# A change to a kernel

A Trainium2 kernel in raw Bass. Each change is traced through the code before it is run; then its result is given, and at the end why.

## The inputs

The reference program's inputs, by name, type and shape:

~~~text
x: float32 [64, 32, 256]
ctx_1024: float32 [64, 257, 256]
L0_xattn_Wq: float32 [256, 256]
L0_xattn_bq: float32 [256]
L0_xattn_Wk: float32 [256, 256]
L0_xattn_bk: float32 [256]
L0_xattn_Wv: float32 [256, 256]
L0_xattn_bv: float32 [256]
L0_xattn_Wo: float32 [256, 256]
L0_xattn_bo: float32 [256]
L0_attn_W_attn: float32 [768, 256]
L0_attn_b_attn: float32 [768]
L0_attn_W_proj: float32 [256, 256]
L0_attn_b_proj: float32 [256]
L0_ffn_router_w: float32 [8, 256]
L0_ffn_router_b: float32 [8]
L0_ffn_expert_w: float32 [8, 256, 256]
L0_ffn_expert_b: float32 [8, 256]
~~~

## The kernel

This version passes the check below. Parts that the changes do not touch are left out, as marked.

~~~python
from contextlib import ExitStack
import concourse.bass as bass
from concourse import mybir
F32 = mybir.dt.float32
BF16 = mybir.dt.bfloat16
I32 = mybir.dt.int32
ALU = mybir.AluOpType
ACT = mybir.ActivationFunctionType
AX = mybir.AxisListType
P = 128
B, LQ, D = 64, 32, 256
LK = 257
LM = 256
H, DH = 16, 16
E = 8
NC = D // P
G = 4
NG = B // G
T = 4
ROWS = G * T
W = LK + 1
SCALE = 0.25
EPS = 1e-5
SHIFT = 8.0
# ... lines 25 to 31 stand in the diff
    def __init__(self, i, c, per=4):
        self.i, self.c, self.per = i, c, per
        self.n, self.half = i * per + c, i * (per // 2) + c // 2
    def plus(self, d):
        return Tile(self.i, self.c + d, self.per)
    def from_two(self):
        return not (isinstance(self.n, int) and self.c < 2)
def normalise(nc, block, x_sb, ident, x_nt, sbuf, psum, sem):
    stats = sbuf("ln_stats", [P, NG, 6])
    mv = sbuf("ln_mv", [P, NG, 2])
    var, inv, root = sbuf("ln_var", [P, NG]), sbuf("ln_inv", [P, NG]), sbuf("ln_root", [P, NG])
    x_n = sbuf("ln_x", [P, 2, D])
    turned_ps = psum("ln_ps", [P, 2, 512])
    stats_made, inv_made, root_made = sem("ln_stats_made"), sem("ln_inv_made"), sem("ln_root_made")
    normed, turned, kept = sem("ln_normed"), sem("ln_turned"), sem("ln_kept")
    dve_ln = sem("dve_ln")
    def vector(dve):
# ... lines 49 to 57 left out
        v.tensor_scalar(var[:, :], mv[:, :, 1], EPS, None, ALU.add).then_inc(dve_ln, 1)
        dve.wait_ge(dve_ln, 3)
        v.reciprocal(inv[:, :], var[:, :]).then_inc(inv_made, 1)
        dve.wait_ge(root_made, 1)
        dve.wait_ge(inv_made, 1)
        v.tensor_tensor(inv[:, :], root[:, :], root[:, :], ALU.mult).then_inc(dve_ln, 1)
        dve.wait_ge(dve_ln, 4)
        v.tensor_tensor(inv[:, :], inv[:, :], var[:, :], ALU.mult).then_inc(dve_ln, 1)
        dve.wait_ge(dve_ln, 5)
        v.tensor_scalar(inv[:, :], inv[:, :], -0.5, 1.5, ALU.mult, ALU.add).then_inc(dve_ln, 1)
        dve.wait_ge(dve_ln, 6)
        v.tensor_tensor(root[:, :], root[:, :], inv[:, :], ALU.mult).then_inc(dve_ln, 1)
# ... lines 70 to 75 left out
    def scalar(act):
        act.wait_ge(inv_made, 1)
        nc.scalar.activation(root[:, :], inv[:, :], ACT.Sqrt).then_inc(root_made, 1)
# ... lines 79 to 91 left out
def queries(nc, a, x_sb, ident, quad_mask, wk, wv, wo, bk, q_t, vl_dram, row):
    with ExitStack() as ctx:
        sb = lambda name, shape, dt=F32: ctx.enter_context(nc.sbuf_tensor(name, shape, dt))
        sem = lambda name: ctx.enter_context(nc.semaphore(name))
# ... lines 96 to 101 left out
        last = sb("last", [P, NC, B])
# ... lines 103 to 111 left out
        with nc.Block() as block:
            ln_vector, ln_scalar, ln_tensor, ln_kept = normalise(nc, block, x_sb, ident, x_nt, sb, ps, sem)
            @block.sync
            def _(sp):
# ... lines 116 to 118 left out
                for t, name in ((wq, "wq"), (wk, "wk"), (wv, "wv"), (wo, "wo"), (bq, "bq"), (bk, "bk"), (bv, "bv"),
                                (bo, "bo"), (last, "ctx_last")):
# ... lines 121 to 130 left out
            def _(dve):
# ... lines 132 to 135 left out
                for c in range(NC):
                    ins = nc.vector.tensor_copy(bv_b[:, c, :], bv[:, c:c + 1].to_broadcast([P, P]))
# ... lines 138 to 146 left out
                nc.vector.tensor_tensor(x_sb[:, :, :], x_sb[:, :, :], row[:, :].unsqueeze(1).to_broadcast([P, NG, D]),
                                        ALU.add).then_inc(row_added, 1)
# ... lines 149 to 159 left out
            def _(pe):
# ... lines 161 to 163 left out
                for c in range(NC):
                    mm = nc.tensor.matmul(last_ps[:, 0:D], last[:, c, :], wv[:, c, :], start=(c == 0), stop=(c == NC - 1))
# ... lines 166 to 179 left out
def build(nc, a, out):
    with ExitStack() as kernel_ctx:
        keep = lambda name, shape, dt=F32: kernel_ctx.enter_context(nc.sbuf_tensor(name, shape, dt))
# ... lines 183 to 185 left out
        ok = keep("ok", [P, ROWS])
        flag = keep("flag", [1, 1], I32)
        cross_attention(nc, a, x_sb, ident, quad_mask, ok, flag)
        attention_and_experts(nc, a, x_sb, ident, quad_mask, out)
def cross_attention(nc, a, x_sb, ident, quad_mask, ok, flag):
    with ExitStack() as ctx:
        sb = lambda name, shape, dt=F32: ctx.enter_context(nc.sbuf_tensor(name, shape, dt))
        sem = lambda name: ctx.enter_context(nc.semaphore(name))
# ... lines 194 to 201 left out
        fast_cross_attention(nc, a, x_sb, ident, quad_mask, ok, wk, wv, wo, bk, q_t, vl_dram)
        raise_flag(nc, ident, ok, flag)
        general_cross_attention(nc, a, x_sb, ident, quad_mask, flag, wk, wv, wo, bk, q_t, vl_dram, row)
def fast_cross_attention(nc, a, x_sb, ident, quad_mask, ok, wk, wv, wo, bk, q_t, vl_dram):
    with ExitStack() as ctx:
        sb = lambda name, shape, dt=F32: ctx.enter_context(nc.sbuf_tensor(name, shape, dt))
        sem = lambda name: ctx.enter_context(nc.semaphore(name))
        ctx_sb = sb("ctx_sb", [P, 2, G, NC, LK])
        k_t = sb("k_t", [P, 2, NC, W])
        q_bd = sb("q_bd", [P, 2, NC, P])
        v_sb = sb("v_sb", [P, 4, G, 2, D])
        s_sb = sb("s_sb", [P, 4, G, T, W])
        sh_sb = sb("sh_sb", [P, 2, G, T, W])
        a_t = sb("a_t", [P, 2, 2, T * P])
        al_t = sb("al_t", [T, 2, P])
        vl = sb("vl", [T, 2, G, D])
        om = sb("om", [P, 2, NC, T, LQ])
        pair_sum = sb("pair_sum", [P, NC, 2, LQ])
        o_sb = sb("o_sb", [P, 2, NC * P])
# ... lines 221 to 226 stand in the diff
        top_sum, above, per_mean, lin = small("top_sum"), small("above"), small("per_mean"), small("lin")
        tau = small("tau")
        low = small("low")
        total, ratio, inv = small("total"), small("ratio"), small("inv")
        count = small("count")
        step_ = small("step_")
        neg4, inv4 = small("neg4", 2), small("inv4", 2)
        f4, d4 = small("f4"), small("d4")
        neg5 = small("neg5", 2)
        weight_sum = small("weight_sum", 2)
        off = small("off")
        ps = lambda name, shape: ctx.enter_context(nc.psum_tensor(name, shape, F32))
        k_ps = ps("k_ps", [P, 2, 512])
        v_ps = ps("v_ps", [P, 512])
        s_ps = ps("s_ps", [P, 2, 512])
        t_ps = ps("t_ps", [P, 1024])
        o_ps = ps("o_ps", [P, 512])
        ctx_in = [sem("ctx_in0"), sem("ctx_in1")]
        vl_in = [sem("vl_in0"), sem("vl_in1")]
        k_made, k_kept = sem("k_made"), sem("k_kept")
        v_made, v_kept = sem("v_made"), sem("v_kept")
        s_made, s_kept, sh_kept = sem("s_made"), sem("s_kept"), sem("sh_kept")
        bd_made = sem("bd_made")
        tau4_made, f4_made, tau5_made = sem("tau4_made"), sem("f4_made"), sem("tau5_made")
        weights_made, a_turned, a_kept = sem("weights_made"), sem("a_turned"), sem("a_kept")
        o_made, o_copied, o_masked = sem("o_made"), sem("o_copied"), sem("o_masked")
        o_paired, o_kept = sem("o_paired"), sem("o_kept")
# ... lines 254 to 260 stand in the diff
                peeled(c)
            with e.Fori(0, (NG - 4) // 4) as i:
                for c in range(3, 7):
                    step(Tile(i, c), True, True, True, True, True)
            for c in range(NG - 1, NG + 3):
                peeled(c)
        with nc.Block() as block:
            @block.sync
            def _(sp):
                def load_ctx(g):
                    sp.dma_start(ctx_sb[:, g.c % 2], a["ctx_t"][bass.ds(g.n, 1)].rearrange("o p b c l -> (o p) b c l")
                                 ).then_inc(ctx_in[g.c % 2], 16)
                def load_vl(g):
                    with nc.allow_non_contiguous_dma(reason="one row of 1 KiB for each quad"):
                        sp.dma_start(vl[:, g.c % 2], vl_dram[bass.ds(g.n * G, G)].rearrange("b t n -> t b n")
                                     ).then_inc(vl_in[g.c % 2], 16)
                def reload_ctx(g):
# ... lines 278 to 295 left out
            def _(pool):
                def block_diagonal(n, par, first):
                    if not first:
                        pool.wait_ge(s_made, n * 2 - 2)
                    qv = q_t[:, :, bass.ds(n * LQ, LQ)].unsqueeze(2).to_broadcast([P, NC, T, LQ])
                    mv = quad_mask[:, :].unsqueeze(1).unsqueeze(3).to_broadcast([P, NC, T, LQ])
                    nc.gpsimd.tensor_tensor(q_bd[:, par].rearrange("p c (j q) -> p c j q", j=T), qv, mv,
                                            ALU.mult).then_inc(bd_made, 1)
                def gather_output(g, b):
                    n = g.n * G + b
                    pool.wait_ge(o_copied, n + 1)
                    mv = quad_mask[:, :].unsqueeze(1).unsqueeze(3).to_broadcast([P, NC, T, LQ])
# ... lines 308 to 310 left out
                    nc.gpsimd.tensor_tensor(pair_sum[:, :, :, :], om[:, b % 2, :, 0:2, :], om[:, b % 2, :, 2:4, :],
                                            ALU.add).then_inc(o_paired, 1)
# ... lines 313 to 315 left out
                    nc.gpsimd.tensor_tensor(o_t[:, g.c % 2, :, b * LQ:(b + 1) * LQ], pair_sum[:, :, 0, :], pair_sum[:, :, 1, :],
                                            ALU.add).then_inc(o_kept, 1)
                    pool.wait_ge(o_kept, n + 1)
                def residual(g):
                    pool.wait_ge(y_copied, g.n + 1)
                    xt = x_sb[:, bass.ds(g.n, 1), :].rearrange("p o d -> p (o d)")
                    nc.gpsimd.tensor_tensor(xt, y_sb[:, :], xt, ALU.add).then_inc(y_kept, 1)
                def step(k, loads, search, refines, outputs, projects):
                    nxt, old = k.plus(1), k.plus(-2)
                    for b in range(G):
                        if loads:
                            block_diagonal(nxt.n * G + b, b % 2, nxt.c == 0 and b < 2)
                        if outputs:
# ... lines 329 to 333 left out
            def _(pe):
                def keys(g, b):
# ... lines 336 to 338 left out
                    for m in range(NC):
                        if not (g.c == 0 and b == 0):
                            pe.wait_ge(k_kept, n * 2 + (m - 1))
                        for c in range(NC):
                            mm = nc.tensor.matmul(k_ps[:, m, 0:LK], wk[:, c, m * P:(m + 1) * P],
# ... lines 344 to 354 left out
                def scores(g, b, pair):
# ... lines 356 to 358 left out
                    if not (g.c == 0 and b == 0 and pair == 0):
                        pe.wait_ge(sh_kept, n * 2 + pair)
                    for u in range(2):
                        h = slice(64 * u, 64 * u + 64)
                        mm = nc.tensor.matmul(s_ps[:, u, 0:W], q_bd[h, b % 2, pair, :], k_t[h, b % 2, pair, :],
                                              start=True, stop=True)
                    mm.then_inc(s_made, 1)
                def turn(g, b):
# ... lines 367 to 373 left out
                    for t in range(T):
                        for j in range(2):
                            nc.tensor.transpose(t_ps[:, (j * T + t) * P:(j * T + t + 1) * P],
                                                s_sb[:, g.c % 4, b, t, j * P:(j + 1) * P], ident[:, :])
                    nc.tensor.transpose(o_ps[0:T, D:D + P], s_sb[:, g.c % 4, b, :, LM], ident[:, :]
# ... lines 379 to 395 left out
                def project(g, outputs):
                    pe.wait_ge(o_kept, g.n * G + G)
                    pe.wait_ge(o_copied, g.n * G + G)
                    if outputs:
# ... lines 400 to 404 left out
                def step(k, loads, search, refines, outputs, projects):
                    nxt, old = k.plus(1), k.plus(-2)
                    for b in range(G):
                        if loads:
                            keys(nxt, b)
                        if b and loads:
                            scores(nxt, b - 1, 1)
                        if b == 0 and search:
                            scores(k, G - 1, 1)
                        if outputs:
                            turn(old, b)
                        if loads:
                            values(nxt, b)
                        if b == 0 and projects:
                            project(k.plus(-3), outputs)
                        if outputs:
                            output(old, b)
                        if loads:
                            scores(nxt, b, 0)
                steps(pe, step)
            @block.scalar
            def _(act):
                def keep_keys(g, b):
                    n = g.n * G + b
                    for m in range(NC):
# ... lines 430 to 432 left out
                        nc.scalar.activation(k_t[:, b % 2, m, 0:LK], k_ps[:, m, 0:LK], ACT.Identity, bias=bk[:, m:m + 1],
                                             accum_out=k_t[:, b % 2, m, LK:W]).then_inc(k_kept, 1)
                def keep_values(g, b):
                    n = g.n * G + b
                    act.wait_ge(v_made, n + 1)
                    if b == 0 and not (g.c < 4 and isinstance(g.n, int)):
                        act.wait_ge(o_made, g.n * G - 12)
                    nc.scalar.activation(v_sb[:, g.c % 4, b].rearrange("p j n -> p (j n)"), v_ps[:, :], ACT.Copy
                                         ).then_inc(v_kept, 1)
                def keep_output(g, b):
                    n = g.n * G + b
                    act.wait_ge(o_made, n + 1)
                    if not (g.c == 0 and b < 2):
                        act.wait_ge(o_masked, n - 1)
                    nc.scalar.activation(o_sb[:, b % 2, :], o_ps[:, 0:D], ACT.Copy).then_inc(o_copied, 1)
                def keep_projected(g, outputs):
                    act.wait_ge(y_made, g.n + 1)
                    if outputs:
                        act.wait_ge(o_made, g.n * G + G + 1)
                    if not g.c == 0:
                        act.wait_ge(y_kept, g.n)
                    nc.scalar.activation(y_sb[:, :], o_ps[:, D:2 * D], ACT.Copy).then_inc(y_copied, 1)
# ... lines 455 to 470 stand in the diff
                    if b == 0:
                        act.wait_ge(tau5_made, g.n + 1)
                    for t in range(T):
                        row, r = s_sb[:, g.c % 4, b, t, 0:LK], b * T + t
                        ins = nc.scalar.activation(row, row, ACT.Relu, bias=neg5[:, g.c % 2, r:r + 1],
                                                   accum_out=weight_sum[:, g.c % 2, r:r + 1])
                    ins.then_inc(weights_made, 1)
                def keep_turned(g, b):
                    n = g.n * G + b
                    act.wait_ge(a_turned, n + 1)
                    if not (g.c == 0 and b < 2):
                        act.wait_ge(o_made, n - 1)
                    nc.scalar.activation(al_t[:, b % 2, :], o_ps[0:T, D:D + P], ACT.Copy)
                    nc.scalar.activation(a_t[:, b % 2].rearrange("p j n -> p (j n)"), t_ps[:, :], ACT.Copy
                                         ).then_inc(a_kept, 1)
                def step(k, loads, search, refines, outputs, projects):
                    nxt, last, old = k.plus(1), k.plus(-1), k.plus(-2)
                    for b in range(G):
                        if loads:
                            keep_keys(nxt, b)
                        if b and loads:
                            keep_scores(nxt, b - 1, 1)
                        if b == 0 and search:
# ... lines 494 to 511 stand in the diff
            @block.vector
            def _(dve):
                class Chain:
                    def __init__(self, semaphore, per):
                        self.sem, self.per = semaphore, per
                    def start(self, g):
                        self.g, self.n = g, 0
                    def __call__(self, ins, meanwhile=None):
                        self.n += 1
                        ins.then_inc(self.sem, 1)
                        if meanwhile:
                            meanwhile()
                        dve.wait_ge(self.sem, self.g.n * self.per + self.n)
                    def post(self, ins):
                        self.n += 1
                        ins.then_inc(self.sem, 1)
                    def settle(self, open_=0):
# ... lines 529 to 535 stand in the diff
                        if r % T == 0:
                            dve.wait_ge(s_kept, (g.n * G + r // T) * 2 + 2)
                            dve.sem_inc(dve_waited, 1)
                        ins = v.max(top[:, r, :], s_sb[:, g.c % 4, r // T, r % T, 0:LK])
                        if r == ROWS - 1:
                            ins.then_inc(top_made, 1)
                def first_guess(g):
                    guess.start(g)
                    eighth, largest_ = top[:, :, 7], top[:, :, 0]
                    sums = s_sb[:, g.c % 4, :, :, LK].rearrange("p b t -> p (b t)")
                    guess(v.tensor_reduce(top_sum[:, 0, :], top[:, :, :], AX.X, ALU.add))
                    guess(v.scalar_tensor_tensor(above[:, 0, :], eighth, -8.0, top_sum[:, 0, :], ALU.mult, ALU.add))
                    guess(v.tensor_scalar(low[:, 0, :], top_sum[:, 0, :], 8 * SHIFT - 1, 0.125, ALU.add, ALU.mult))
                    guess(v.scalar_tensor_tensor(low[:, 0, :], largest_, SHIFT - 1, low[:, 0, :], ALU.add, ALU.max))
                    guess(v.scalar_tensor_tensor(per_mean[:, 0, :].rearrange("p (b t) -> p b t", t=T), s_sb[:, g.c % 4, :, :, LK], -1.0 / LK,
                                                 eighth.rearrange("p (b t) -> p b t", t=T), ALU.mult, ALU.add))
                    guess(v.tensor_scalar(lin[:, 0, :], per_mean[:, 0, :], GUESS[3], GUESS[1], ALU.mult, ALU.add))
                    guess(v.tensor_tensor(lin[:, 0, :], lin[:, 0, :], above[:, 0, :], ALU.mult))
                    guess(v.scalar_tensor_tensor(lin[:, 0, :], per_mean[:, 0, :], GUESS[2], lin[:, 0, :], ALU.mult, ALU.add))
                    guess(v.scalar_tensor_tensor(tau[:, 0, :], lin[:, 0, :], GUESS[0] + SHIFT, eighth, ALU.add, ALU.add))
                    guess.end()
                def sums_above(g, t):
                    for r in range(ROWS):
                        row = sh_sb[:, g.c % 2, r // T, r % T, 0:LK]
                        if r >= JUNK:
                            newton.settle(JUNK - 1)
                        newton.post(v.scalar_tensor_tensor(junk_v[:, r % JUNK, :], row, t[:, 0, r:r + 1], row, ALU.is_gt,
                                                           ALU.mult, accum_out=total[:, 0, r:r + 1]))
                    newton.settle()
                def newton_round(t, fast, inverse, meanwhile):
                    other = lambda j: lambda: meanwhile(j)
                    newton(v.reciprocal(inv[:, 0, :], t[:, 0, :]), other(0))
                    newton(v.tensor_tensor(ratio[:, 0, :], total[:, 0, :], inv[:, 0, :], ALU.mult), other(1))
                    newton(v.tensor_scalar(count[:, 0, :], ratio[:, 0, :], -0.45, ROUND, ALU.add, ALU.add), other(2))
                    newton(v.tensor_scalar(count[:, 0, :], count[:, 0, :], -ROUND, 1.0, ALU.add, ALU.max), other(3))
                    newton(v.reciprocal(inverse, count[:, 0, :]), other(4))
                    newton(v.scalar_tensor_tensor(ratio[:, 0, :], total[:, 0, :], -1.0, inverse, ALU.add, ALU.mult), other(5))
                    newton(v.tensor_tensor(low[:, 0, :], low[:, 0, :], ratio[:, 0, :], ALU.max), other(6))
                    if fast:
                        newton(v.tensor_tensor(step_[:, 0, :], ratio[:, 0, :], tau[:, 0, :], ALU.subtract), other(7))
                        newton(v.scalar_tensor_tensor(inv[:, 0, :], step_[:, 0, :], 0.25, count[:, 0, :], ALU.mult, ALU.mult))
                        newton(v.tensor_tensor(inv[:, 0, :], inv[:, 0, :], step_[:, 0, :], ALU.mult))
                        newton(v.tensor_tensor(inv[:, 0, :], inv[:, 0, :], ratio[:, 0, :], ALU.add))
                        newton(v.tensor_tensor(tau[:, 0, :], inv[:, 0, :], low[:, 0, :], ALU.max))
                def check_sums(g):
                    dve.wait_ge(weights_made, g.n * G + G)
                    result.start(g)
# ... lines 583 to 590 stand in the diff
                def step(k, loads, search, refines, outputs, projects):
                    nxt, last, old = k.plus(1), k.plus(-1), k.plus(-2)
                    if search:
                        largest(k, range(3 * T, ROWS))
                        dve.wait_ge(top_made, k.n + 1)
                        first_guess(k)
                        newton.start(k)
# ... lines 598 to 609 stand in the diff
                        newton_round(low, False, inv4[:, k.c % 2, :], lambda j: largest(nxt, (T + j,)) if loads and j < T else None)
                        v.tensor_scalar(neg4[:, k.c % 2, :], low[:, 0, :], -1.0, SHIFT, ALU.mult, ALU.add).then_inc(tau4_made, 1)
                        newton.end()
                    elif loads:
                        largest(nxt, range(T, 2 * T))
                    if outputs:
# ... lines 616 to 622 stand in the diff
    with ExitStack() as ctx:
        sb = lambda name, shape, dt=F32: ctx.enter_context(nc.sbuf_tensor(name, shape, dt))
        sem = lambda name: ctx.enter_context(nc.semaphore(name))
        least, least_all = sb("least", [P, 1]), sb("least_all", [1, 1])
        turned = ctx.enter_context(nc.psum_tensor("flag_ps", [P, 512], F32))
        least_made, flag_turned, flag_made = sem("least_made"), sem("flag_turned"), sem("flag_made")
        with nc.Block() as block:
            @block.vector
            def _(dve):
                nc.vector.tensor_reduce(least[:, :], ok[:, :], AX.X, ALU.min).then_inc(least_made, 1)
                dve.wait_ge(flag_turned, 1)
                nc.vector.tensor_reduce(least_all[:, :], turned[0:1, 0:P], AX.X, ALU.min).then_inc(flag_made, 1)
                dve.wait_ge(flag_made, 1)
                nc.vector.tensor_copy(flag[:, :], least_all[:, :]).then_inc(flag_made, 1)
                dve.wait_ge(flag_made, 2)
            @block.tensor
            def _(pe):
# ... lines 640 to 642 left out
def general_cross_attention(nc, a, x_sb, ident, quad_mask, flag, wk, wv, wo, bk, q_t, vl_dram, row):
    with ExitStack() as ctx:
        sb = lambda name, shape, dt=F32: ctx.enter_context(nc.sbuf_tensor(name, shape, dt))
        sem = lambda name: ctx.enter_context(nc.semaphore(name))
        ps = lambda name, shape: ctx.enter_context(nc.psum_tensor(name, shape, F32))
        ctx_sb = sb("g_ctx", [P, G, NC, LK])
        vl = sb("g_vl", [T, G, D])
        k_t = sb("g_k", [P, NC, LK])
        q_bd = sb("g_bd", [P, NC, P])
        v_sb = sb("g_v", [P, 2, D])
        s_sb = sb("g_s", [P, T, LK])
        zeros = sb("g_zeros", [P, LK])
        junk = sb("g_junk", [P, 2, T, LK])
        low, excess, count, inv, neg = (sb(f"g_{n}", [P, T]) for n in ("low", "excess", "count", "inv", "neg"))
# ... lines 657 to 669 left out
        v_made, v_kept, newton, stepped, w_made, turned, a_kept = (sem(f"g_{n}") for n in (
            "v_made", "v_kept", "newton", "stepped", "w_made", "turned", "a_kept"))
        o_made, o_masked, o_kept, y_made, y_kept = (sem(f"g_{n}") for n in ("o_made", "o_masked", "o_kept", "y_made", "y_kept"))
        START, EACH = 3, 4
        with nc.Block() as block:
# ... lines 675 to 690 left out
            def _(pool):
                with needed(pool):
                    with pool.Fori(0, B) as n:
                        pool.wait_ge(s_made, n)
                        qv = q_t[:, :, bass.ds(n * LQ, LQ)].unsqueeze(2).to_broadcast([P, NC, T, LQ])
                        mv = quad_mask[:, :].unsqueeze(1).unsqueeze(3).to_broadcast([P, NC, T, LQ])
# ... lines 697 to 700 left out
            def _(pe):
                with needed(pe):
                    with pe.Fori(0, NG) as g:
                        pe.wait_ge(loaded, g * 16 + 16)
                        pe.wait_ge(vl_loaded, g * 16 + 16)
                        for b in range(G):
                            n = g * G + b
                            pe.wait_ge(v_kept, n)
                            for m in range(NC):
                                for c in range(NC):
                                    mm = nc.tensor.matmul(kv_ps[:, m, 0:LK], wk[:, c, m * P:(m + 1) * P], ctx_sb[:, b, c, :],
# ... lines 712 to 716 left out
                            for t in range(T):
                                h = slice(64 * (t % 2), 64 * (t % 2) + 64)
                                mm = nc.tensor.matmul(s_ps[:, t, 0:LK], q_bd[h, t // 2, :], k_t[h, t // 2, :],
# ... lines 720 to 729 left out
                            for t in range(T):
                                for j in range(2):
                                    nc.tensor.transpose(t_ps[:, j, t * P:(t + 1) * P], s_sb[:, t, j * P:(j + 1) * P], ident[:, :])
                            nc.tensor.transpose(o_ps[0:T, D:D + P], s_sb[:, :, LM], ident[:, :]).then_inc(turned, 1)
# ... lines 734 to 752 left out
            def _(act):
                with needed(act):
                    with act.Fori(0, B) as n:
                        act.wait_ge(k_made, n + 1)
                        for m in range(NC):
                            ins = nc.scalar.activation(k_t[:, m, :], kv_ps[:, m, 0:LK], ACT.Identity, bias=bk[:, m:m + 1])
                        ins.then_inc(k_kept, 1)
                        act.wait_ge(s_made, n + 1)
                        nc.scalar.activation(s_sb[:, :, :], s_ps[:, :, 0:LK], ACT.Copy).then_inc(s_kept, 1)
# ... lines 762 to 768 left out
            def _(dve):
                v = nc.vector
                with needed(dve):
# ... lines 772 to 774 left out
                    v.tensor_tensor(x_sb[:, :, :], x_sb[:, :, :], row[:, :].unsqueeze(1).to_broadcast([P, NG, D]), ALU.add
                                    ).then_inc(row_added, 1)
                    dve.wait_ge(row_added, 1)
                    with dve.Fori(0, NG) as g:
                        for b in range(G):
# ... lines 780 to 782 left out
                            v.tensor_reduce(low[:, :], s_sb[:, :, :], AX.X, ALU.max).then_inc(newton, 1)
                            dve.wait_ge(newton, done + 1)
                            v.tensor_scalar(low[:, :], low[:, :], -1.0, None, ALU.add).then_inc(newton, 1)
                            dve.wait_ge(newton, done + 2)
                            dve.sem_inc(dve_waited, 1)
                            with dve.Fori(0, SLOW_STEPS) as k:
                                at = done + k * EACH + 2
                                for t in range(T):
                                    v.scalar_tensor_tensor(junk[:, 0, t, :], s_sb[:, t, :], low[:, t:t + 1], zeros[:, :],
                                                           ALU.subtract, ALU.max, accum_out=excess[:, t:t + 1])
                                    ins = v.tensor_scalar(junk[:, 1, t, :], s_sb[:, t, :], low[:, t:t + 1], None, ALU.is_gt,
                                                          ALU.add, accum_out=count[:, t:t + 1])
                                ins.then_inc(newton, 1)
                                dve.wait_ge(newton, at + 1)
                                v.tensor_scalar(count[:, :], count[:, :], 1.0, None, ALU.max).then_inc(newton, 1)
                                dve.wait_ge(newton, at + 2)
                                v.reciprocal(inv[:, :], count[:, :]).then_inc(newton, 1)
                                dve.wait_ge(newton, at + 3)
                                v.scalar_tensor_tensor(inv[:, :], excess[:, :], -1.0, inv[:, :], ALU.add, ALU.mult
                                                       ).then_inc(newton, 1)
                                dve.wait_ge(newton, at + 4)
                                v.scalar_tensor_tensor(low[:, :], inv[:, :], 0.0, low[:, :], ALU.max, ALU.add
                                                       ).then_inc(stepped, 1)
                                dve.wait_ge(stepped, n * SLOW_STEPS + k + 1)
                            v.tensor_scalar(neg[:, :], low[:, :], -1.0, None, ALU.mult).then_inc(newton, 1)
                            dve.wait_ge(newton, done + START + EACH * SLOW_STEPS)
                            for t in range(T):
                                ins = v.tensor_scalar(s_sb[:, t, :], s_sb[:, t, :], neg[:, t:t + 1], 0.0, ALU.add, ALU.max)
# ... lines 811 to 813 left out
                            mv = quad_mask[:, :].unsqueeze(1).unsqueeze(3).to_broadcast([P, NC, T, LQ])
                            v.tensor_tensor(om[:, :, :, :], ov, mv, ALU.mult).then_inc(o_masked, 1)
                            dve.wait_ge(o_masked, n + 1)
                            v.tensor_reduce(o_t[:, :, b * LQ:(b + 1) * LQ], om[:, :, :, :].rearrange("p c j q -> p c q j"),
                                            AX.X, ALU.add).then_inc(o_kept, 1)
# ... lines 819 to 821 left out
                        v.tensor_tensor(xt, y_ps[:, 0:D], xt, ALU.add).then_inc(y_kept, 1)
                        dve.wait_ge(y_kept, g + 1)
                dve.nop()
def attention_and_experts(nc, a, x_sb, ident, quad_mask, out):
    with ExitStack() as ctx:
        sb = lambda name, shape, dt=F32: ctx.enter_context(nc.sbuf_tensor(name, shape, dt))
        sem = lambda name: ctx.enter_context(nc.semaphore(name))
# ... lines 829 to 849 left out
        s_sb = sb("s_s", [P, 2, T * G, LQ])
        top, den, inv = sb("s_top", [P, T * G]), sb("s_den", [P, T * G]), sb("s_inv", [P, T * G])
# ... lines 852 to 893 left out
        def head_mask(n):
            return quad_mask[:, :].unsqueeze(1).unsqueeze(3).to_broadcast([P, n, T, LQ])
        with nc.Block() as block:
# ... lines 897 to 911 left out
            def _(pool):
# ... lines 913 to 920 left out
                def block_diagonal(g):
                    pool.wait_ge(qk_kept, g.n + 1)
                    if g.from_two():
                        pool.wait_ge(s_made, g.n - 1)
                    for c in range(NC):
                        qv = q_t[:, g.c % 2, c, :].rearrange("p (b q) -> p b q", b=G).unsqueeze(2).to_broadcast([P, G, T, LQ])
                        ins = nc.gpsimd.tensor_tensor(q_bd[:, g.c % 2, c].rearrange("p b (j q) -> p b j q", j=T), qv,
                                                      head_mask(G), ALU.mult)
                    ins.then_inc(bd_made, 1)
                def residual_input(g):
                    if g.from_two():
# ... lines 932 to 935 left out
                    nc.gpsimd.tensor_tensor(xr[:, g.c % 2, :], xt, row[:, :], ALU.add).then_inc(xr_made, 1)
                def gather_output(g, c):
# ... lines 938 to 943 left out
                    nc.gpsimd.tensor_tensor(o_pair[:, half, :, :], om[:, half, 0:2, :], om[:, half, 2:4, :], ALU.add
                                            ).then_inc(o_paired, 1)
                    pool.wait_ge(o_paired, n + 1)
                    if c == 0 and g.from_two():
                        pool.wait_ge(y_made, g.n - 1)
                    nc.gpsimd.tensor_tensor(o_t[:, g.c % 2, c].rearrange("p (b q) -> p b q", b=G), o_pair[:, half, 0, :],
                                            o_pair[:, half, 1, :], ALU.add).then_inc(o_kept, 1)
# ... lines 951 to 963 left out
            def _(pe):
# ... lines 965 to 1002 left out
                def turn_probs(g):
                    pe.wait_ge(probs_made, g.n + 1)
                    for t in range(T):
                        mm = nc.tensor.transpose(s_ps[:, t % 2, t // 2 * P:(t // 2 + 1) * P],
                                                 s_sb[:, g.c % 2, t * G:(t + 1) * G, :].rearrange("p b k -> p (b k)"), ident[:, :])
# ... lines 1008 to 1058 left out
                def step(k, prepares, projects, attends, leads, ends):
                    nxt, last, done = k.plus(1), k.plus(-1), k.plus(-2)
                    if attends:
                        scores(k)
                    if projects:
                        turn_first(nxt)
                    if ends:
                        experts(done, 0)
                    if leads:
                        project_out(last)
                    if ends:
                        experts(done, 1)
                    if projects:
                        project_in(nxt)
# ... lines 1073 to 1081 left out
                    if leads:
                        turn_second(last)
# ... lines 1084 to 1087 left out
                    if leads:
                        route(last)
                steps(pe, step)
            @block.scalar
            def _(act):
# ... lines 1093 to 1098 left out
                def keep_projections(g):
                    act.wait_ge(qk_made, g.n + 1)
                    if g.from_two():
# ... lines 1102 to 1109 left out
                def keep_values(g):
                    act.wait_ge(v_made, g.n + 1)
                    if g.from_two():
                        act.wait_ge(o_made, g.n * 2 - 2)
                    for b in range(G):
                        ins = nc.scalar.activation(v_sb[:, g.c % 2, b, :], a_ps[:, D:2 * D], ACT.Copy,
                                                   scale=batch_mask[:, b:b + 1])
                    ins.then_inc(v_kept, 1)
                def step(k, prepares, projects, attends, leads, ends):
                    nxt, last, done = k.plus(1), k.plus(-1), k.plus(-2)
                    if projects:
                        act.wait_ge(turned1, nxt.n + 1)
                        nc.scalar.activation(xt1[:, nxt.c % 2].rearrange("p c n -> p (c n)"), a_ps[:, 0:D], ACT.Copy).then_inc(kept1, 1)
                    if attends:
                        act.wait_ge(masked, k.n + 1)
                        sv = s_sb[:, k.c % 2].rearrange("p r k -> p (r k)")
                        nc.scalar.activation(sv, sv, ACT.Exp).then_inc(exp_made, 1)
                    if projects:
                        keep_projections(nxt)
# ... lines 1129 to 1137 left out
                    if projects:
                        keep_values(nxt)
                    if attends:
                        keep_output(k, 0)
                    if leads:
                        act.wait_ge(turned2, last.n + 1)
                        nc.scalar.activation(xt2[:, last.c % 2].rearrange("p c n -> p (c n)"), c_ps[:, D:2 * D], ACT.Copy
# ... lines 1145 to 1147 left out
                    if leads:
                        act.wait_ge(r_top_made, last.n + 1)
                        nc.scalar.activation(r_exp[:, :], c_ps[:, D:D + E], ACT.Exp, bias=r_top[:, :], accum_out=r_den[:, :]
# ... lines 1151 to 1153 left out
            def _(dve):
# ... lines 1155 to 1163 left out
                v.tensor_scalar(var1[:, :], mv[:, :, 1], EPS, None, ALU.add).then_inc(var1_made, 1)
                dve.wait_ge(w_in, 11 * 16)
                for c in range(NC):
                    ins = v.tensor_copy(b_vb[:, c, :], b_v[:, c:c + 1].to_broadcast([P, P]))
# ... lines 1168 to 1175 left out
                v.tensor_scalar(half1[:, :], half1[:, :], -0.5, 1.5, ALU.mult, ALU.add).then_inc(ln1, 1)
# ... lines 1177 to 1181 left out
                class Chain:
                    def __init__(self, semaphore, per):
                        self.sem, self.per = semaphore, per
                    def start(self, g):
                        self.g, self.n = g, 0
                    def __call__(self, ins):
                        self.n += 1
                        ins.then_inc(self.sem, 1)
                        dve.wait_ge(self.sem, self.g.n * self.per + self.n)
                    def end(self):
                        assert self.n == self.per, self.n
                soft, second, route, total = Chain(softmax, 4), Chain(dve_second, 6), Chain(dve_route, 4), Chain(dve_total, 4)
                def normalise_first(g):
                    if g.from_two():
# ... lines 1196 to 1203 left out
                def residual(g):
# ... lines 1205 to 1208 left out
                    v.tensor_tensor(x2t, c_ps[:, 0:D], xr[:, g.c % 2, :], ALU.add).then_inc(x2_made, 1)
# ... lines 1210 to 1213 left out
                    v.tensor_scalar(var2[:, :], mv2[:, 1:2], EPS, None, ALU.add).then_inc(var2_made, 1)
                    dve.wait_ge(var2_made, g.n + 1)
                def normalise_second(g):
# ... lines 1217 to 1219 left out
                    second(v.tensor_scalar(half2[:, :], half2[:, :], -0.5, 1.5, ALU.mult, ALU.add))
                    second(v.tensor_tensor(half2[:, :], half2[:, :], root2[:, :], ALU.mult))
                    second.end()
                    if g.from_two():
# ... lines 1224 to 1226 left out
                def mask_scores(g):
                    soft.start(g)
                    dve.wait_ge(s_made, g.n + 1)
                    sv = s_sb[:, g.c % 2]
                    for u in range(2):
                        for w in range(2):
                            t = 2 * w + u
                            ins = v.tensor_tensor(sv[:, t * G:(t + 1) * G, :],
                                                  s_ps[:, u, w * P:(w + 1) * P].rearrange("p (b k) -> p b k", k=LQ),
                                                  causal[:, :].unsqueeze(1).to_broadcast([P, G, LQ]), ALU.add)
                    soft(ins)
                    soft(v.tensor_reduce(top[:, :], sv, AX.X, ALU.max))
                    v.tensor_tensor(sv, sv, top[:, :].unsqueeze(2).to_broadcast([P, T * G, LQ]), ALU.subtract).then_inc(masked, 1)
                def normalise_probs(g):
                    dve.wait_ge(exp_made, g.n + 1)
                    sv = s_sb[:, g.c % 2]
                    soft(v.tensor_reduce(den[:, :], sv, AX.X, ALU.add))
                    soft(v.reciprocal(inv[:, :], den[:, :]))
                    v.tensor_tensor(sv, sv, inv[:, :].unsqueeze(2).to_broadcast([P, T * G, LQ]), ALU.mult).then_inc(probs_made, 1)
# ... lines 1246 to 1248 left out
                def gates(g):
# ... lines 1250 to 1255 left out
                    if g.from_two():
# ... lines 1257 to 1260 left out
                    route.end()
                def combine(g, p):
                    at = acc[:, g.c % 2, :]
                    if p == 0:
                        total.start(g)
                        if g.from_two():
                            dve.wait_ge(stored[g.c % 2], g.half * 16)
                    dve.wait_ge(e_made, g.n * 4 + (p + 1))
                    for e in (2 * p, 2 * p + 1):
                        ins = v.scalar_tensor_tensor(at, e_ps[:, p % 2, (e % 2) * D:(e % 2 + 1) * D], gate[:, g.c % 2, e:e + 1],
                                                     x2[:, g.c % 2, :] if e == 0 else at, ALU.mult, ALU.add)
# ... lines 1272 to 1275 left out
                def add_biases(g):
                    dve.wait_ge(eb_made, g.n + 1)
                    at = acc[:, g.c % 2, :]
                    v.tensor_tensor(at, c_ps[:, 0:D], at, ALU.add).then_inc(eb_taken, 1)
                    dve.wait_ge(eb_taken, g.n + 1)
                def step(k, prepares, projects, attends, leads, ends):
                    last, done = k.plus(-1), k.plus(-2)
# ... lines 1283 to 1289 left out
                    if leads:
                        residual(last)
                    if ends:
                        combine(done, 1)
                    if leads:
                        normalise_second(last)
# ... lines 1296 to 1300 left out
                    if ends:
                        combine(done, 3)
                        total.end()
                    if leads:
                        likeliest(last)
# ... lines 1306 to 1318 left out
def lay_out(**inputs):
# ... lines 1320 to 1324 left out
    ctx_t = c.transpose(0, 2, 1).reshape(NG, G, NC, P, LK).transpose(0, 3, 1, 2, 4)
# ... lines 1326 to 1346 left out
~~~

## The check

Each version is built for the chip and then run in the instruction-level simulator with its race detector on. The run must end, and the outputs must be finite and agree with the reference within bounds. A version can fail by a data race, a semaphore race, a deadlock, NaN or inf, wrong values, a read of memory that it has not written, or a refusal by the build. The simulator fills memory that was never written with NaN and refuses most reads of bytes that still belong to an earlier tile.

## Change 1, to the kernel above

~~~diff
--- before.py
+++ after.py
@@ -25,7 +25,8 @@
 ROUND = 1.5 * 2.0 ** 23
 TOL = 2e-5
 GUESS = (-0.0292, -0.0017, -0.1859, 0.264)
-EXACT_ROWS = (range(5), range(5, 10), range(10, ROWS))
+ACT_ROWS = (range(4), range(4, 7), range(7, 10))
+DVE_ROWS = range(10, 16)
 JUNK = 4
 SLOW_STEPS = 40
 class Tile:
@@ -221,6 +222,8 @@
         y_sb = sb("y_sb", [P, D])
         o_t = sb("o_t", [P, 2, NC, P])
         junk_v = sb("junk_v", [P, JUNK, LK], BF16)
+        junk_x = sb("junk_x", [P, 2, LK], BF16)
+        zero = sb("zero", [P, 1])
         junk_a = sb("junk_a", [P, JUNK, LK], BF16)
         small = lambda name, n=1, dt=F32: sb(name, [P, n, ROWS], dt)
         top = sb("top", [P, ROWS, 8])
@@ -254,7 +257,7 @@
         y_made, y_copied, y_kept = sem("y_made"), sem("y_copied"), sem("y_kept")
         top_made, dve_first, d4_made = sem("top_made"), sem("dve_first"), sem("d4_made")
         dve_waited = sem("dve_waited")
-        dve_newton, dve_guess, dve_out = sem("dve_newton"), sem("dve_guess"), sem("dve_out")
+        dve_newton, dve_guess, dve_exact, dve_out = (sem(n) for n in ("dve_newton", "dve_guess", "dve_exact", "dve_out"))
         def steps(e, step):
             peeled = lambda c: step(Tile(0, c), *(0 <= c + d < NG for d in (1, 0, -1, -2, -3)))
             for c in range(-1, 3):
@@ -455,16 +458,19 @@
                 def keep_scores(g, b, pair):
                     n = g.n * G + b
                     act.wait_ge(s_made, n * 2 + (pair + 1))
+                    if b == 0 and pair == 0 and g.from_two():
+                        act.wait_ge(tau4_made, g.n - 1)
                     nc.scalar.activation(s_sb[:, g.c % 4, b, 2 * pair:2 * pair + 2, :], s_ps[:, :, 0:W], ACT.Copy
                                          ).then_inc(s_kept, 1)
                     nc.scalar.activation(sh_sb[:, g.c % 2, b, 2 * pair:2 * pair + 2, :], s_ps[:, :, 0:W], ACT.Copy,
                                          bias=SHIFT).then_inc(sh_kept, 1)
+                len_act = DVE_ROWS[0]
                 def exact_excess(g, rows):
                     for r in rows:
                         if r == 0:
                             act.wait_ge(tau4_made, g.n + 1)
                         if r >= JUNK:
-                            act.wait_ge(f4_made, g.n * ROWS + (r - JUNK + 1))
+                            act.wait_ge(f4_made, g.n * len_act + (r - JUNK + 1))
                         nc.scalar.activation(junk_a[:, r % JUNK, :], s_sb[:, g.c % 4, r // T, r % T, 0:LK], ACT.Relu,
                                              bias=neg4[:, g.c % 2, r:r + 1], accum_out=f4[:, 0, r:r + 1]).then_inc(f4_made, 1)
                 def weights(g, b):
@@ -494,18 +500,16 @@
                             keep_scores(k, G - 1, 1)
                         if outputs:
                             keep_turned(old, b)
-                        if loads:
-                            keep_values(nxt, b)
-                        if outputs:
                             if b < G - 1:
                                 weights(old, b + 1)
                             keep_output(old, b)
                         if b == 0 and projects:
                             keep_projected(k.plus(-3), outputs)
-                        if refines and b < 3:
-                            exact_excess(last, EXACT_ROWS[b])
                         if loads:
                             keep_scores(nxt, b, 0)
+                            keep_values(nxt, b)
+                        if refines and b < 3:
+                            exact_excess(last, ACT_ROWS[b])
                         if refines and b == G - 1:
                             weights(last, 0)
                 steps(act, step)
@@ -529,7 +533,7 @@
                         dve.wait_ge(self.sem, self.g.n * self.per + (self.n - open_))
                     def end(self):
                         assert self.n == self.per, self.n
-                newton, guess, result = Chain(dve_newton, 3 * ROWS + 32), Chain(dve_guess, 9), Chain(dve_out, 3)
+                newton, guess, exact, result = Chain(dve_newton, 3 * ROWS + 32), Chain(dve_guess, 9), Chain(dve_exact, len(DVE_ROWS)), Chain(dve_out, 3)
                 v = nc.vector
                 def largest(g, rows):
                     for r in rows:
@@ -583,8 +587,19 @@
                     result(v.tensor_scalar(off[:, 0, :], weight_sum[:, g.c % 2, :], 1.0, None, ALU.subtract))
                     result(v.tensor_tensor(off[:, 0, :], off[:, 0, :], off[:, 0, :], ALU.mult))
                     result(v.scalar_tensor_tensor(ok[:, :], off[:, 0, :], TOL * TOL, ok[:, :], ALU.is_le, ALU.mult))
+                def exact_excess(g, rows):
+                    for r in rows:
+                        if r == DVE_ROWS[0]:
+                            exact.start(g)
+                        if r >= DVE_ROWS[0] + 2:
+                            exact.settle(1)
+                        exact.post(v.scalar_tensor_tensor(junk_x[:, r % 2, :], s_sb[:, g.c % 4, r // T, r % T, 0:LK],
+                                                          neg4[:, g.c % 2, r:r + 1], zero[:, 0:1].to_broadcast([P, LK]), ALU.add,
+                                                          ALU.max, accum_out=f4[:, 0, r:r + 1]))
                 def refine(g):
-                    dve.wait_ge(f4_made, (g.n + 1) * ROWS)
+                    dve.wait_ge(f4_made, (g.n + 1) * DVE_ROWS[0])
+                    exact.settle()
+                    exact.end()
                     v.scalar_tensor_tensor(d4[:, 0, :], f4[:, 0, :], -1.0, inv4[:, g.c % 2, :], ALU.add, ALU.mult).then_inc(d4_made, 1)
                     dve.wait_ge(d4_made, g.n + 1)
                     v.tensor_tensor(neg5[:, g.c % 2, :], neg4[:, g.c % 2, :], d4[:, 0, :], ALU.subtract).then_inc(tau5_made, 1)
@@ -598,12 +613,15 @@
                         dve.wait_ge(sh_kept, (k.n + 1) * (2 * G))
                         newton(v.tensor_tensor(tau[:, 0, :], tau[:, 0, :], low[:, 0, :], ALU.max))
                         sums_above(k, tau)
-                        newton_round(tau, True, inv[:, 0, :], lambda j: None)
+                        newton_round(tau, True, inv[:, 0, :], lambda j: exact_excess(last, DVE_ROWS[j:j + 1]) if refines else None)
                         sums_above(k, tau)
                         newton_round(tau, True, inv[:, 0, :], lambda j: largest(nxt, (j,)) if loads and j < T else None)
                         sums_above(k, low)
-                    elif loads:
-                        largest(nxt, range(T))
+                    else:
+                        if refines:
+                            exact_excess(last, DVE_ROWS)
+                        if loads:
+                            largest(nxt, range(T))
                     if refines:
                         refine(last)
                     if search:
@@ -616,7 +634,8 @@
                         check_sums(old)
                     if loads:
                         largest(nxt, range(2 * T, 3 * T))
-                v.memset(ok[:, :], 1.0).then_inc(dve_first, 1)
+                v.memset(ok[:, :], 1.0)
+                v.memset(zero[:, :], 0.0).then_inc(dve_first, 1)
                 dve.wait_ge(dve_first, 1)
                 steps(dve, step)
 def raise_flag(nc, ident, ok, flag):
~~~

### Trace

1. Hunks in order.
- Constants: `ACT_ROWS` is rows 0-3, 4-6, 7-9; `DVE_ROWS` is 10-15.
- Buffers: `junk_x` [P,2,257] bf16 and `zero` [P,1] fp32.
- Semaphore `dve_exact` is added.
- ACT `keep_scores`: a new wait on `tau4_made`. ACT `exact_excess`: `f4_made` counts 10 per group.
- ACT `step`: `keep_values` and the exact rows move after `keep_scores(nxt, b, 0)`.
- DVE: chain `exact` with per 6, a new `exact_excess`, and `refine` waits on both shares.
- DVE `step`: exact rows enter the first Newton round, or the else branch.
- Start: a memset of `zero` takes over the `dve_first` increment.

2. Row coverage. ACT does 4+3+3 = 10 rows at b = 0, 1, 2. DVE calls `exact_excess(last, DVE_ROWS[j:j+1])` for j = 0..7 in the fast round: j = 0..5 gives rows 10..15, and j = 6, 7 give empty ranges. All 16 columns of `f4` are written before `d4` reads them.

3. Counts. ACT, group g, row 4 waits for `f4_made` at 10g+1, which is row 0 of g, the last user of `junk_a` slot 0; row 9 waits for 10g+6, row 5. DVE waits for 10(g+1). In `exact`, `start` runs at row 10. Row 12 has n = 2, so `settle(1)` waits for 6g+1, row 10 done and `junk_x` slot 0 free. Row 15 has n = 5 and waits for 6g+4, row 13 done. `exact.settle()` waits for 6g+6, and the `end` assertion sees 6. The Newton count stays 1 + 3·16 + 12 + 12 + 7 = 80 = 3·16+32, since the callbacks post on another semaphore.

4. Across groups, ACT row 0 of g overwrites `junk_a` slot 0, last used by row 8 of g-1. ACT first waits `tau4_made` at g+1; DVE issued that increment in step g after `refine(g-1)`, which waited for all 10(g) increments. Closed.

5. Does DVE read `neg4` of `last` before its write has landed? The write increments only `tau4_made`, and DVE never waits on it. The Trainium skill's VectorE page warns that DRAIN does not make a same-engine read-after-write safe, but that a semaphore removes the hazard. In step k with search, `dve.wait_ge(top_made, k.n + 1)` waits for a `max` issued after the `neg4` write. DVE is a strict FIFO through one pipeline, and `top` itself relies on the same thing: only row 15 increments. In step k = 16 there is no search. However, step 15 has outputs, and `check_sums` comes after the `neg4` write with three `result(...)` ops, each waited for. Both paths have a later completed DVE instruction before row 10.

6. `neg4` reuse: step k writes slot k%2, last read by group k-2. ACT's reads were waited for through `f4_made` in step k-1's `refine`, DVE's through `exact.settle()`. The `neg5` read of `neg4` is followed by waited Newton instructions.

7. `f4` reuse. ACT writes rows 0-9 of g after `tau4_made` g+1, which comes after DVE's `d4` read for g-1. DVE's own writes come after `dve.wait_ge(d4_made, g.n + 1)`. The two engines write disjoint columns.

8. `s_sb` rows 10-15 of `last`: `largest` waited for `s_kept` on them. Their in-place overwrite by ACT `weights` waits for `tau5_made`, issued after `exact.settle()`. The slot is refilled by group last+4, far later. ACT does `keep_scores(nxt)` in slot (k+1)%4 while DVE reads slot (k-1)%4.

9. Moving the exact rows removes an implicit guard: their `tau4_made` wait used to precede `keep_scores(nxt, 0, 0)` and protected `sh_sb`. For g = nxt = k+1, slot g%2 was read by `sums_above(g-2)`. The new line waits for `tau4_made` at g-1, the increment of group g-2, issued after its third sweep and after `newton.settle()`. g = 0, 1 use fresh slots. In step k = 1, nxt = 2 waits for 1; in the loop `from_two` is true; the last, nxt = 15, waits for 14. It covers b > 0 too, being earlier in ACT's queue.

10. Can the new wait deadlock? In step k ACT waits for tau4 of k-1. DVE step k-1 needs, before it, `s_kept` of group k up to b = 1, pair 1, which ACT copies in step k-1 at b = 2. It also needs `f4_made` of k-2, given by ACT in step k-1 at b ≤ 2. None of this lies behind the wait. In step k, `refine(last)` needs `largest(nxt, 0..3)`, so pair 1 of b = 0, copied at ACT's b = 1. ACT's `weights(last, 0)` wait comes only at b = 3. No cycle.

11. `keep_values` moved later. PE issues `values(nxt, b)` before `output(old, b)` and `scores(nxt, b, 0)`. If `values` waits for `v_ps` to be free, it needs `v_kept` of quad b-1, which ACT gives in trip b-1, still before. `output(old, b)` uses v of group k-2. The waits inside `values`, `turn` and `output` are left out. The `v_sb` guard `o_made` at 4g-12 is unchanged and was already behind in the queue. `o_ps` still orders through `sh_kept`: `keep_output` and `keep_projected` stay before `keep_scores(nxt, b, 0)`, which PE's `scores(nxt, b, 1)` waits for before the next `turn`.

12. Operands: `scalar_tensor_tensor` takes SBUF inputs starting at partition 0, a [P,1] fp32 scalar and a broadcast tensor. The bf16 junk with fp32 `accum_out` matches the form used in `sums_above`. The value is sum of max(s + neg4, 0), ACT's Relu sum; the general path uses `ALU.max` with `accum_out` as a sum too. `zero` is written before `dve.wait_ge(dve_first, 1)`, and the earlier `ok` memset completes ahead of it.

13. Space, bytes per partition. The printed fast buffers are: ctx 16448, k_t 4128, q_bd 2048, v 32768, s 66048, sh 33024, a_t 8192, al_t 1024, vl 8192, om 2048, pair 512, o_sb 2048, y 1024, o_t 2048, junks 4112, top 512, small 1408. They sum to 185584. Held outside, as their uses imply: x_sb 16384, q_t 16384, three weights 6144, row 1024, ident 512, and about 100 more. That gives about 226130. Adding 1032 gives about 227160, below 224 KiB = 229376. The 208 KiB figure cannot be the bound here, since the earlier version already exceeded it. The outer allocations are left out, so the roughly 2 KiB margin is an estimate.

14. Weighing: no fault found. The riskiest new access is DVE's read of `neg4` without a wait on its own semaphore, closed by `dve.wait_ge(top_made, k.n + 1)` and, for the last group, by the `result` waits. Remaining risks are SBUF space and the unseen PE waits. The forecast is a pass.

Verdict before the run: it passes the check (chance of passing: 86 in 100).

### Result

The version passed the check.

## Why change 1 passed

A near version failed with a data race:

~~~text
RaceCondition: Single-core race (core 0)
WRITE(sh_sb) without proper synchronization with prior op READ(sh_sb) which is DVE instruction #120, but this WRITE is only synchronized with DVE instructions through #63.
[cut]
~~~

From that version to this one:

~~~diff
--- before.py
+++ after.py
@@ -459,4 +459,6 @@
                     n = g.n * G + b
                     act.wait_ge(s_made, n * 2 + (pair + 1))
+                    if b == 0 and pair == 0 and g.from_two():
+                        act.wait_ge(tau4_made, g.n - 1)
                     nc.scalar.activation(s_sb[:, g.c % 4, b, 2 * pair:2 * pair + 2, :], s_ps[:, :, 0:W], ACT.Copy
                                          ).then_inc(s_kept, 1)
~~~

The change takes away an ordering that nothing names. `sh_sb` has two slots, `g.c % 2`, so copying group `nxt` overwrites the slot that DVE's `sums_above` sweeps, the last of them over `low`, read for group `nxt - 2` one step earlier. Before, ACT ran `exact_excess(last, EXACT_ROWS[b])` ahead of `keep_scores(nxt, b, 0)`. Its row 0 waited for `tau4_made` at `g.n + 1`, and that protected the slot. After the change the exact rows follow the copy, so that wait comes too late.

The added `act.wait_ge(tau4_made, g.n - 1)` restores the order. For group g it needs the increment of group g-2, posted after that group's last sweep and `newton.settle()`. Groups 0 and 1 use fresh slots. Trips b > 0 come later in ACT's in-order queue.

The near version differs only in lacking those two lines, and the message reports `WRITE(sh_sb)` unordered with `READ(sh_sb)` by DVE #120, synchronised only through #63. Which ACT copy and which sweep these are is not printed; likely the copy of group 2 against a sweep of group 0. The rule, that a rewrite must be ordered after the earlier reads, comes from the message; the slot arithmetic comes from the code. Neither version's run shows what the chip does: not run.

The trace in hindsight. The forecast was right. Step 9 decided it: it named the wait that moved behind the copy, the two slots, and the new line with the right values (g = 2 waits for 1, g = 15 waits for 14). 

Recounted: chain `newton` 1 + 48 + 12 + 12 + 7 = 80; `exact` 6; `f4_made` 10 a group; printed buffers 185584 bytes, plus 1032.

Step 11 rested partly on left-out waits in `values`, `turn` and `output`. Its `o_ps` argument through `sh_kept` covers only steps with `loads`, not those for k = 15 to 17. Step 13 guessed the outer buffers. The result settles, for the build and simulator, the space, the legality of the new operands, the absence of deadlock and those unseen waits.

To carry over. When work that begins with a semaphore wait is moved behind another write on the same engine, list every buffer that the wait guarded by its place in the queue, and check that a wait for the right group's count still precedes the rewrite of each slot.
